# A change to a kernel

A Trainium2 kernel in raw Bass. Each change is traced through the code before it is run; then its result is given, and at the end why.

## The inputs

From the reference program:

~~~python
kernel_name = 'mk_gnn_preln_d1_gnn_r64_b75b6d'
_drawn_inputs = setup_inputs
def setup_inputs(seed: int=0):
    np.random.seed(seed)
    _w = jnp.asarray
    def _rec_inputs():
        import jax
        import jax.numpy as jnp
        _gk = jax.random.key(seed)
        x = -0.000202 + 1 * jax.random.normal(jax.random.fold_in(_gk, 1), (100000, 128), jnp.float32)
        src = jax.random.randint(jax.random.fold_in(_gk, 2), (50000,), 0, 100000, jnp.int32)
        dst = jax.random.randint(jax.random.fold_in(_gk, 3), (50000,), 0, 100000, jnp.int32)
        _o = jnp.argsort(dst, stable=True)
        src = src[_o]
        dst = dst[_o]
        edge_type_4 = jax.random.randint(jax.random.fold_in(_gk, 12), (50000,), 0, 4, jnp.int32)
        return (x, src, dst, edge_type_4)
    x, src, dst, edge_type_4 = _rec_inputs()
    def _L0_gnn_setup():
        import jax, jax.numpy as jnp
        import numpy as np
        N_NODES = 50000
        N_EDGES = 10000
        HIDDEN = 128
        EDGE_TYPES = 4
        key = jax.random.key(seed)
        ks = jax.random.split(key, 12)
        H, T = (HIDDEN, EDGE_TYPES)
        s1 = 1.0 / np.sqrt(2 * H)
        s2 = 1.0 / np.sqrt(H)
        return {'x': jax.random.normal(ks[0], (N_NODES, H), dtype=jnp.float32), 'edge_index': jax.random.randint(ks[1], (2, N_EDGES), 0, N_NODES, dtype=jnp.int64), 'edge_type': jax.random.randint(ks[2], (N_EDGES,), 0, T, dtype=jnp.int64), 'W1': jax.random.uniform(ks[3], (T, 2 * H, H), jnp.float32, -s1, s1), 'b1': jax.random.uniform(ks[4], (T, H), jnp.float32, -s1, s1), 'W2': jax.random.uniform(ks[5], (T, H, H), jnp.float32, -s2, s2), 'b2': jax.random.uniform(ks[6], (T, H), jnp.float32, -s2, s2), 'W_ih': jax.random.uniform(ks[7], (3 * H, H), jnp.float32, -s2, s2), 'W_hh': jax.random.uniform(ks[8], (3 * H, H), jnp.float32, -s2, s2), 'b_ih': jax.random.uniform(ks[9], (3 * H,), jnp.float32, -s2, s2), 'b_hh': jax.random.uniform(ks[10], (3 * H,), jnp.float32, -s2, s2)}
    _L0_gnn_all = _L0_gnn_setup()
    _L0_gnn_in = {k: v for k, v in _L0_gnn_all.items() if k in ('W1', 'b1', 'W2', 'b2', 'W_ih', 'W_hh', 'b_ih', 'b_hh')}
    del _L0_gnn_all
    return {'x': x, 'src': src, 'dst': dst, 'edge_type_4': edge_type_4, 'L0_gnn_W1': _L0_gnn_in['W1'], 'L0_gnn_b1': _L0_gnn_in['b1'], 'L0_gnn_W2': _L0_gnn_in['W2'], 'L0_gnn_b2': _L0_gnn_in['b2'], 'L0_gnn_W_ih': _L0_gnn_in['W_ih'], 'L0_gnn_W_hh': _L0_gnn_in['W_hh'], 'L0_gnn_b_ih': _L0_gnn_in['b_ih'], 'L0_gnn_b_hh': _L0_gnn_in['b_hh']}
def setup_inputs(seed=0):
    import zlib
    import numpy as np
    out = dict(_drawn_inputs(seed))
    spreads = {}
    factors = {'L0_gnn_b1': 27.024, 'L0_gnn_b2': 6.062, 'L0_gnn_b_hh': 4.909, 'L0_gnn_b_ih': 2.683}
    for name, (base, spread) in spreads.items():
        noise = np.random.default_rng([zlib.crc32(name.encode()), seed]).standard_normal(out[name].shape)
        drawn = base * np.exp(spread * noise) if base else spread * noise
        out[name] = jnp.asarray(drawn.astype(out[name].dtype))
    for name, factor in factors.items():
        out[name] = (out[name] * factor).astype(out[name].dtype)
    return out
~~~

## The kernel

This version passes the check below. Parts that the changes do not touch are left out, as marked.

~~~python
from contextlib import ExitStack
import concourse.bass as bass
from concourse import mybir
F32 = mybir.dt.float32
F32R = mybir.dt.float32r
I32 = mybir.dt.int32
ALU = mybir.AluOpType
ACT = mybir.ActivationFunctionType
AX_X = mybir.AxisListType.X
P = 128
D = 128
TYPES = 4
TILES = 4
GROUP = TILES * P
# ... lines 15 to 23 left out
TAG = 2 * D
UNROLL = 8
HEAD = 64
LAG = 20
# ... lines 28 to 34 stand in the diff
SPAN = (1 << 12) - 1
WRITE_FROM = 16
WRITE_EVERY = 4
WRITE_HEAD = 112
# ... lines 39 to 44 stand in the diff
    return not isinstance(value, int) or value > 0
def within(g, count):
    return not isinstance(g, int) or 0 <= g < count
def uses(g, slot, ring, inc):
    return (g - slot) * (inc // ring) + inc
# ... lines 50 to 57 left out
def gnn_layer(nc, x, edge_rows, dst_cols, dst_flat, types, W1, b1, W2, b2, WihT, WhhT, b_ih, b_hh, out):
    NODES = x.shape[0]
    NG = groups_of(NODES)
    EG = edge_rows.shape[1]
    ECOLS = EG * TILES
    EROWS = ECOLS * P
    SEGMENTS = -(-ECOLS // P)
# ... lines 65 to 69 left out
    WRITES = SEGMENTS * TYPES * 2 * len(PIECES)
    lists = nc.dram_tensor("lists", (JUNK + WRITES * P * LONGEST, 2), I32, kind="Internal").ap()
    DENSE = TYPES * CAP
    MROWS = DENSE + NG * GROUP
# ... lines 74 to 79 stand in the diff
            return ctx.enter_context(nc.sbuf_tensor(name, shape, dt))
        def sem(name):
            return ctx.enter_context(nc.semaphore(name))
        iota_i = sb("iota_i", [P, HALF], I32)
        iota = sb("iota", [P, HALF])
        part_i = sb("part_i", [P, 1], I32)
        part = sb("part", [P, 1])
        ident = sb("ident", [P, P])
        base_i = sb("base_i", [P, 2 * NG], I32)
# ... lines 89 to 111 left out
        list_rows = sb("list_rows", [P, SEGMENTS, len(PIECES), 2, TYPES], I32)
# ... lines 113 to 115 left out
        bound = sb("bound", [P, 4])
        rank_i = sb("rank_i", [P, 4], I32)
# ... lines 118 to 140 left out
        e_msg = sb("e_msg", [P, UNROLL, 2, 260], F32R)
        bn = sb("bn", [P, 2, LN_COLS, 3])
        half_var = sb("half_var", [P, LN_COLS])
        three_halves = sb("three_halves", [P, LN_COLS])
        root = sb("root", [P, LN_COLS])
        root2 = sb("root2", [P, LN_COLS])
        root_t = sb("root_t", [P, LN_COLS])
        root_u = sb("root_u", [P, LN_COLS])
        rstd = sb("rstd", [P, 2, LN_COLS])
# ... lines 150 to 161 left out
        n_t = sb("n_t", [P, 2, GROUP])
        n_n = sb("n_n", [P, 2, GROUP])
# ... lines 164 to 169 left out
        type_rows = borrow(n_t[:], 0, GROUP).bitcast(I32).rearrange("p (k c) -> p k c", k=TILES)
        type_rows_f = borrow(n_t[:], GROUP, GROUP).rearrange("p (k c) -> p k c", k=TILES)
        edge_cols = borrow(n_n[:], 0, 2 * ECOLS).bitcast(I32).rearrange("p (g k) -> p g k", k=2 * TILES)
        place, type_cols = (borrow(n_zc[:], at, ECOLS) for at in (0, ECOLS))
        spread_rows = borrow(n_xh[:], ECOLS, TYPES * CAP * 2 // P).bitcast(I32)
        passed = n_x[:].rearrange("p r w -> p (r w)")[:, 0:SEGMENTS * 4 * P].rearrange(
# ... lines 176 to 183 stand in the diff
        descends = borrow(n_zc[:], 0, ECOLS)
        b2_two, b2_hi, b2_lo, b2_parts = (
            e_msg[:].rearrange("p r t w -> p (r t w)")[:, at * TYPES * D:(at + 1) * TYPES * D] for at in range(4))
        b2_two, b2_parts = b2_two.bitcast(F32), b2_parts.bitcast(F32)
        ends = n_d[:].rearrange("p r w -> p (r w)").bitcast(I32).rearrange("p (k e c) -> p k e c", k=SEGMENTS, e=2)
        keys = borrow(n_out[:], 0, 2 * SEGMENTS * P).bitcast(I32).rearrange("p (k s c) -> p k s c", k=SEGMENTS, s=2)
        masks = n_sel[:].rearrange("p r k w -> p (r k w)").rearrange("p (k t c) -> p k t c", k=SEGMENTS, t=TYPES)
        pick_in = borrow(n_h[:], 0, 2 * P).rearrange("p (s c) -> p s c", s=2)
        tops, heights = (borrow(n_h[:], at * P, 2 * LONGEST).rearrange("p (s n) -> p s n", s=2) for at in (2, 3))
        forward, levels = (borrow(n_h[:], at * P, 2 * LONGEST).bitcast(I32).rearrange("p (s n) -> p s n", s=2)
                           for at in (4, 5))
        key_rise = borrow(n_h[:], 6 * P, P)
        key_level = borrow(n_h[:], 7 * P, P).bitcast(I32)
        early = e_msg[:].rearrange("p r t w -> p (r t w)")[:, UNROLL // 2 * 520:].bitcast(F32)
        picks_0 = early[:, 0:4 * P].bitcast(I32).rearrange("p (t s w) -> p t s w", t=TYPES, s=2)
        real, kind_rows = early[:, 6 * P:7 * P], early[:, 7 * P:8 * P]
        spare_i, spare = early[:, 8 * P:9 * P].bitcast(I32), early[:, 9 * P:10 * P]
        rows_work = early[:, 10 * P:11 * P]
        src_f = early[:, 11 * P:11 * P + ECOLS]
        ROW_COLS = 2 * len(PIECES) * TYPES
        spare_rows_i = spare_i[:, 0:SEGMENTS * ROW_COLS].rearrange("p (k z s t) -> p k z s t", k=SEGMENTS, z=len(PIECES), s=2)
        spare_rows = spare[:, 0:SEGMENTS * ROW_COLS].rearrange("p (k z s t) -> p k z s t", k=SEGMENTS, z=len(PIECES), s=2)
        list_base_i = spare_i[:, SEGMENTS * ROW_COLS:SEGMENTS * ROW_COLS + TYPES]
        list_base = spare[:, SEGMENTS * ROW_COLS:SEGMENTS * ROW_COLS + TYPES]
        first_row = rows_work[:, 0:TYPES]
        over = rows_work[:, TYPES:TYPES + len(PIECES) * TYPES].rearrange("p (z t) -> p z t", z=len(PIECES))
        chosen = rows_work[:, 16:16 + len(PIECES) * TYPES].rearrange("p (z t) -> p z t", z=len(PIECES))
        found_here = rows_work[:, 96:96 + TYPES]
        target = rows_work[:, 32:32 + ROW_COLS].rearrange("p (z s t) -> p z s t", z=len(PIECES), s=2)
# ... lines 213 to 215 left out
        counted = sb("counted", [P, SEGMENTS, TYPES + 1])
# ... lines 217 to 257 left out
        s_counted = sem("s_counted")
        s_based = sem("s_based")
        s_rowed = sem("s_rowed")
# ... lines 261 to 266 stand in the diff
        s_starts_two = sem("s_starts_two")
        s_odd = sem("s_odd")
        s_odd_summed = sem("s_odd_summed")
# ... lines 270 to 302 left out
        l_left = [sem(f"l_left{n}") for n in range(2)]
        l_listed = [[sem(f"l_listed{k}_{pair_}") for pair_ in range(2)] for k in range(SEGMENTS)]
# ... lines 305 to 308 left out
        ln_seeded = sem("ln_seeded")
        ln_ops = sem("ln_ops")
        ln_rooted = sem("ln_rooted")
# ... lines 312 to 314 left out
        e_normed = sem("e_normed")
# ... lines 316 to 357 left out
        def unit_rows(table, q, pair_):
            two = table[2 * pair_ * CAP:2 * (pair_ + 1) * CAP, :].rearrange("(t c) w -> c t w", t=2)
            return two[bass.ds((q - pair_) * (P // 2), P), :, :]
        def segment_of(q):
            return min(SEGMENTS - 1, -(-(q // 2 + 1 + MARGIN) // (P // TILES)) - 1)
        seg_rows = [min(P, ECOLS - k * P) for k in range(SEGMENTS)]
        @block.sync
        def _(sp):
            def load_segment(k):
                rows = slice(0, seg_rows[k])
                flat = slice(k * P * P, k * P * P + seg_rows[k] * P)
                sp.dma_start(type_rows[rows, k, :], types[0, flat].rearrange("(c p) -> c p", p=P)).then_inc(s_rows[k], 16)
                sp.dma_start(ends[rows, k, 1, :], dst_flat[flat].rearrange("(c p) -> c p", p=P)).then_inc(s_rows[k], 16)
            load_segment(0)
            sp.dma_start(edge_cols, edge_rows).then_inc(s_edges, 16)
# ... lines 373 to 378 stand in the diff
            sp.dma_start(w2[:], W2.rearrange("t p o -> p t o")).then_inc(s_weights, 16)
            sp.dma_start(wih[:], WihT).then_inc(s_weights, 16)
            sp.dma_start(whh[:], WhhT).then_inc(s_weights, 16)
# ... lines 382 to 384 left out
            sp.dma_start(b2_two[:], b2.rearrange("(a t) o -> a (t o)", a=1).to_broadcast([P, TYPES * D])
                         ).then_inc(s_weights, 16)
            def load_rows(q, m):
# ... lines 388 to 394 stand in the diff
            for n in range(2):
                sp.dma_start(pairs[:, n, :], dst_flat[n:n + EROWS].rearrange("(p c) -> p c", p=P)
                             ).then_inc(s_pairs, 16)
            def starts_and_general(i):
# ... lines 399 to 407 left out
                if i == GENERAL_STEP:
                    sp.wait_ge(s_general, 1)
                    with sp.If(sp.value_load(general[:], min_val=0, max_val=1) > 0):
# ... lines 411 to 415 left out
                        with sp.Fori(0, NODE_TILES) as n:
                            sp.dma_start(node_sums[bass.ds(n * P, P), :], g_zero).then_inc(g_cleared, 16)
                        sp.dma_start(node_sums[NG * GROUP:NG * GROUP + P, :], g_zero).then_inc(g_cleared, 16)
                        sp.wait_ge(g_scattered, 16 * ECOLS)
                        sp.dma_start(g_row_in, node_sums[0:P, :]).then_inc(g_loaded, 16)
                        with sp.Fori(0, NODE_TILES) as n:
# ... lines 422 to 425 left out
                            sp.dma_start(g_row_in, node_sums[bass.ds(n * P + P, P), :]).then_inc(g_loaded, 16)
                        sp.wait_ge(g_starts, 1)
                    sp.wait_ge(s_starts, 16)
            def step(i, m):
# ... lines 430 to 437 left out
                if isinstance(i, int) and i == LIST_HEAD - 1:
                    for k in range(segment_of(q) + 1, SEGMENTS):
                        for pair_ in range(2):
                            wait_listed(k, pair_)
# ... lines 442 to 471 left out
        def _(pool):
            G = nc.gpsimd
            G.iota(iota_i[:], pattern=[[1, HALF]], base=0, channel_multiplier=0)
            G.iota(part_i[:], pattern=[[0, 1]], base=0, channel_multiplier=1)
            G.iota(spread_rows.rearrange("p (a n k) -> p a n k", a=3, k=2), pattern=[[0, 3], [1, TYPES * CAP // P // 3], [0, 2]],
                   base=0, channel_multiplier=0).then_inc(s_spread, 1)
            G.iota(spare_i[:, 0:SEGMENTS * ROW_COLS], pattern=[[P * LONGEST, SEGMENTS * ROW_COLS]], base=JUNK,
                   channel_multiplier=LONGEST)
            G.iota(list_base_i, pattern=[[CAP, TYPES]], base=0, channel_multiplier=0)
            G.iota(base_i[:], pattern=[[HALF, 2 * NG]], base=0, channel_multiplier=0)
            G.iota(bound_i[:], pattern=[[HALF, 4]], base=0, channel_multiplier=4 * HALF)
            G.iota(limit_i[:], pattern=[[0, 16]], base=(AHEAD + 1) // 2 * P, channel_multiplier=P)
            G.iota(bound_line_i, pattern=[[HALF, 4 * P]], base=0, channel_multiplier=0)
            G.memset(three_halves[:], 1.5)
            G.memset(g_power[:], -0.5).then_inc(s_iota, 1)
            def write_half(h):
                job, side = h // 2, h % 2
# ... lines 489 to 495 stand in the diff
                                         source[:, at:at + 2 * size], None).then_inc(written, 16)
            def wait_half(h):
                job, side = h // 2, h % 2
# ... lines 499 to 505 stand in the diff
                    for t in range(2):
                        G.indirect_dma_start(e_x[:, s, 2 * end + t, :], None, x,
                                             bass.IndirectOffsetOnAxis(ap=rows_now[:, s, t, end:end + 1], axis=0)
                                             ).then_inc(e_gathered[s], 16)
            def transfers_may_start(turn):
                pool.wait_ge(l_gated, turn)
                G.tensor_tensor(gate_word[:, 0:1], g_power[0:1, 0:1], g_power[0:1, 0:1], ALU.add).then_inc(l_gated, 1)
            def general_sums():
                pool.wait_ge(s_general, 1)
                with pool.If(pool.value_load(general[:], min_val=0, max_val=1) > 0):
                    pool.wait_ge(g_cleared, 16 * (NODE_TILES + 1))
                    G.tensor_tensor(gate_word[:, 1:2], g_power[0:1, 0:1], g_power[0:1, 0:1], ALU.add).then_inc(g_gated, 1)
                    with pool.Fori(0, ECOLS) as c:
                        pool.wait_ge(g_indexed, c + 1)
                        pool.wait_ge(g_gated, 3 * c + 1)
                        G.tensor_tensor(gate_word[:, 1:2], g_power[0:1, 0:1], g_power[0:1, 0:1], ALU.add).then_inc(g_gated, 1)
                        for end in range(2):
                            G.indirect_dma_start(g_x[:, end, :], None, x,
                                                 bass.IndirectOffsetOnAxis(ap=g_idx[:, end:end + 1], axis=0)
                                                 ).then_inc(g_xed, 16)
                        G.indirect_dma_start(g_sum, None, node_sums,
                                             bass.IndirectOffsetOnAxis(ap=g_idx[:, 2:3], axis=0)).then_inc(g_fetched, 16)
                        pool.wait_ge(g_vared, c + 1)
                        G.tensor_tensor(g_rstd[:], g_var[:], g_power[:], ALU.pow).then_inc(g_rooted, 1)
                        pool.wait_ge(g_summed, c + 1)
                        pool.wait_ge(g_gated, 3 * c + 2)
                        G.tensor_tensor(gate_word[:, 1:2], g_power[0:1, 0:1], g_power[0:1, 0:1], ALU.add).then_inc(g_gated, 1)
                        G.indirect_dma_start(node_sums, bass.IndirectOffsetOnAxis(ap=g_idx[:, 2:3], axis=0),
                                             g_sum, None).then_inc(g_scattered, 16)
                        pool.wait_ge(g_scattered, 16 * c + 16)
                        pool.wait_ge(g_gated, 3 * c + 3)
                        G.tensor_tensor(gate_word[:, 1:2], g_power[0:1, 0:1], g_power[0:1, 0:1], ALU.add).then_inc(g_gated, 1)
# ... lines 538 to 546 stand in the diff
                if not within(g, NG):
                    return
                if isinstance(g, int) and g == 0:
                    pool.wait_ge(s_bases, 1)
                pool.wait_ge(n_windowed[s], uses(g, s, 4, 128))
                if due(g - 1):
                    pool.wait_ge(n_seled, g - 1)
                G.tensor_tensor(n_rel[:, s % 2, :].rearrange("p (h k) -> p h k", h=2),
                                n_win[:, s, :, TAG].bitcast(F32).rearrange("p (h k) -> p h k", h=2),
                                base[:, bass.ds(2 * g, 2)].unsqueeze(2).to_broadcast([P, 2, 2]), ALU.add).then_inc(n_reled, 1)
            def inverse_roots(i, m):
# ... lines 558 to 569 stand in the diff
                    linked(G.tensor_tensor(root_u[:], root_t[:], half_var[:], ALU.mult))
                    linked(G.tensor_tensor(root_t[:], three_halves[:], root_u[:], ALU.subtract), 1 if new is not None else 2)
                    if new is not None:
                        linked(G.tensor_tensor(new[:], root_t[:], old[:], ALU.mult))
                if due(first - 4):
                    pool.wait_ge(e_normed, first - 4)
                if due(first - LAG + 5):
                    pool.wait_ge(n_normed, first - LAG + 5)
                G.tensor_tensor(rstd[:, slot, :], root_t[:], root[:], ALU.mult).then_inc(ln_rooted, 4)
            def half_of(i):
                if not isinstance(i, int) or i < WRITE_FROM or (i - WRITE_FROM) % WRITE_EVERY:
# ... lines 581 to 583 left out
            def step(i, m):
                h = half_of(i)
                if within(i, UNITS):
                    pool.wait_ge(l_loaded[m % UNROLL], uses(i, m % UNROLL, UNROLL, 16))
                    if due(i - 7):
                        pool.wait_ge(e_normed, i - 7)
                if h is not None:
# ... lines 591 to 593 left out
                transfers_may_start(i + 1 + 2 * TYPES)
# ... lines 595 to 598 left out
                if within(i, UNITS):
                    gather(i, m, (1,))
                if h is not None:
                    write_half(h)
# ... lines 603 to 613 stand in the diff
        @block.vector
        def _(dve):
            V = nc.vector
            chain = [0]
            def link(ins):
                chain[0] += 1
                ins.then_inc(s_prep, 1)
                dve.wait_ge(s_prep, chain[0])
            def begin():
                V.memset(counted[:], 0.0)
# ... lines 624 to 640 left out
            def count_segment(k):
# ... lines 642 to 651 left out
                V.tensor_copy(counted_r[:, k, :], counted[:, k, :]).then_inc(s_counted, 1)
# ... lines 653 to 655 left out
            def key_segment(k):
# ... lines 657 to 660 left out
                link(V.tensor_scalar(key_top[rows, k:k + 1], first_f[rows, k:k + 1],
                                     float(SPAN + (KEY_ONE >> VALUE_BITS)), float(1 << VALUE_BITS), ALU.add, ALU.mult))
                link(V.tensor_scalar(key_rise[rows, :], ends[rows, k, 1, :], -float(1 << VALUE_BITS), key_top[rows, k:k + 1],
                                     ALU.mult, ALU.add))
                V.tensor_scalar(key_level[rows, :], key_rise[rows, :], float(KEY_ONE),
                                float(KEY_ONE + (SPAN << VALUE_BITS)), ALU.max, ALU.min)
# ... lines 667 to 669 left out
                link(V.tensor_tensor(keys[rows, k, 1, :], keys[rows, k, 0, :],
                                     turn_mask[rows, 1:2].to_broadcast([seg_rows[k], P]), ALU.bitwise_xor))
            def row_segment(k):
                rows = slice(0, seg_rows[k])
                n = seg_rows[k]
                dve.wait_ge(s_based, k + 1)
                link(V.scalar_tensor_tensor(out=found_here[rows, :], in0=bank[2][rows, k * TYPES:(k + 1) * TYPES],
# ... lines 677 to 695 stand in the diff
                out = (picks_0[rows, t] if k == 0 else picks[rows, job - TYPES]).rearrange("p s (n e) -> p s n e", e=2)
                def after(n):
                    dve.wait_ge(s_pick, PICK_OPS * job + n)
                V.tensor_tensor(pick_in[rows], keys[rows, k].bitcast(F32),
                                masks[rows, k, t, :].bitcast(F32).unsqueeze(1).to_broadcast([seg_rows[k], 2, P]), ALU.mult
                                ).then_inc(s_pick, 1)
                after(1)
                for n in range(LONGEST // 8):
# ... lines 704 to 729 left out
                for side in range(2):
                    turned = heights[rows, side, ::-1] if side else heights[rows, side, :]
                    V.tensor_scalar(out[:, side, :, 1], turned, float(NODES - 1), 0.0, ALU.min, ALU.max).then_inc(s_pick, 1)
# ... lines 733 to 738 left out
            def type_edges():
# ... lines 740 to 746 left out
                V.tensor_copy(type_cols, bank[0][:, 0:ECOLS]).then_inc(g_type_rows, 1)
                dve.wait_ge(g_type_rows, 2)
                for t in range(TYPES):
                    V.tensor_scalar(place, type_cols, float(t), None, ALU.is_equal).then_inc(g_type_rows, 1)
                    dve.wait_ge(g_type_rows, 3 + 2 * t)
                    V.scalar_tensor_tensor(out=is_type[:, t, :], in0=dst_f[:], scalar=float(NODES), in1=place,
                                           op0=ALU.is_lt, op1=ALU.mult).then_inc(g_type_rows, 1)
                    dve.wait_ge(g_type_rows, 4 + 2 * t)
            def prepare_weights():
# ... lines 756 to 763 left out
                V.scalar_tensor_tensor(out=b2_rows[:], in0=b2_lo[:].bitcast(F32), scalar=row_is[:, 1:2],
                                       in1=b2_parts[:], op0=ALU.mult, op1=ALU.add).then_inc(s_edges_ready, 1)
                link(V.tensor_tensor(bsum[:], bih[:], bhh[:], ALU.add))
                V.tensor_scalar(bneg[:], bsum[:], -1.0, None, ALU.mult).then_inc(s_gates_ready, 1)
                V.tensor_scalar(base[:], base_i[:], -1.0, None, ALU.mult).then_inc(s_bases, 1)
            def rank_bounds():
                V.tensor_copy(bound[:], bound_i[:])
                link(V.tensor_copy(bound_line, bound_line_i))
                for k in range(SEGMENTS):
                    rows = slice(0, seg_rows[k])
                    ins = V.tensor_scalar(passed[rows, k, :], bound_line[rows, :], last_f[rows, k:k + 1], None, ALU.is_gt)
# ... lines 775 to 777 left out
                V.tensor_scalar(rank_i[:], ranked[:, :, TYPES], float(ECOLS - 1), None, ALU.min).then_inc(s_rank_i, 1)
            def list_totals():
                link(V.tensor_copy(listed[:], bank[3][:, 64:64 + SEGMENTS * TYPES].rearrange("p (k t) -> p k t", k=SEGMENTS)))
# ... lines 781 to 791 stand in the diff
                                                in1=count[:, :, t], op0=ALU.add, op1=ALU.add))
                V.tensor_copy(starts_i[:], starts_f[:].rearrange("p b t -> p (b t)")).then_inc(s_starts_i, 1)
            def check_inputs():
                dve.wait_ge(s_pairs, 32)
# ... lines 796 to 812 stand in the diff
                link(V.tensor_reduce(odd[:, 7:8], far_end[:], AX_X, ALU.add))
                totals = listed[:, SEGMENTS - 1, :]
                link(V.tensor_scalar(odd_some[:, 0:4], totals, float(WIN), None, ALU.is_lt))
                link(V.tensor_scalar(odd_some[:, 4:8], totals, float(CAP - WIN), None, ALU.is_gt))
                link(V.tensor_reduce(odd[:, 2:3], odd_some[:, 0:8], AX_X, ALU.add))
                dve.wait_ge(s_starts_two, 32)
                link(V.tensor_tensor(odd_some[0:BP, :], starts_two[:, 1, :], starts_two[:, 0, :], ALU.subtract))
                link(V.tensor_scalar(odd_some[0:BP, :], odd_some[0:BP, :], float(WIN), None, ALU.is_gt))
                link(V.tensor_reduce(odd[0:BP, 3:4], odd_some[0:BP, :], AX_X, ALU.add))
                link(V.tensor_scalar(limit[:], limit_i[:], float(CAP), float(-WIN), ALU.min, ALU.add))
                limits = limit[:].rearrange("p (b t) -> p b t", t=TYPES)
                late = odd_some[:].rearrange("p (b t) -> p b t", t=TYPES)
                for t in range(TYPES):
                    ins = V.scalar_tensor_tensor(out=late[0:BP, :, t], in0=limits[0:BP, :, t], scalar=float(t * CAP),
                                                 in1=starts_f[0:BP, :, t], op0=ALU.add, op1=ALU.is_lt)
# ... lines 828 to 831 left out
                V.tensor_scalar(general[:], bank[BT[0]][0:1, 0:1], 0.5, None, ALU.is_gt).then_inc(s_general, 1)
            def general_sums():
                dve.wait_ge(s_general, 1)
                with dve.If(dve.value_load(general[:], min_val=0, max_val=1) > 0):
                    type_edges()
                    V.memset(g_zero, 0.0).then_inc(g_blank, 1)
                    with dve.Fori(0, ECOLS) as c:
# ... lines 839 to 842 left out
                        V.tensor_copy(g_idx[:, 2:3], dst_i[:, bass.ds(c, 1)]).then_inc(g_indexed, 1)
# ... lines 844 to 848 left out
                        V.tensor_scalar(g_spread, ones128[:], g_dst[:], None, ALU.mult).then_inc(g_spreaded, 1)
# ... lines 850 to 854 left out
                        V.scalar_tensor_tensor(out=g_shift[:], in0=g_mv[:, :, 0], scalar=-1.0, in1=g_rstd[:],
                                               op0=ALU.mult, op1=ALU.mult).then_inc(g_ops, 1)
# ... lines 857 to 870 left out
                        V.tensor_scalar(g_msg, bank[2][:, 0:D], g_types[:, 0:1], None, ALU.mult).then_inc(g_messaged, 1)
# ... lines 872 to 887 left out
                    with dve.Fori(0, NODE_TILES) as n:
# ... lines 889 to 892 left out
                        V.tensor_scalar(g_tag[:], g_tag[:], float(P), None, ALU.add).then_inc(g_blank, 1)
                        dve.wait_ge(g_blank, 2 * n + 4)
                        V.tensor_tensor(g_row_out[:, D:2 * D].bitcast(F32R), g_row_in, g_row_out[:, 0:D],
                                        ALU.subtract).then_inc(g_split, 1)
# ... lines 897 to 910 left out
            def node_stats(g, m, batch_m):
                s, r, slot = m % UNROLL, batch_m % 4, batch_m % UNROLL // 4
                tail = isinstance(g, int) and g == NG - 1
                dve.wait_ge(n_loaded[s], uses(g, s, UNROLL, 16) + (16 * (len(parts) - 1) if tail else 0))
                for k in range(0, TILES, 2):
                    last = tile_pair_stats(slot, 8 * r + 4 + k,
                                           n_x[:, s, k * D:(k + 2) * D].rearrange("p (t d) -> p t d", t=2))
                return last
            def ln_part(i, m, place):
                third = m % 4
                first = i - third - 4
                if third == 3 or not within(first, LN_END):
                    return
                slot = (m - third - 4) % UNROLL // 4
                if (third, place) == (0, 5):
                    dve.wait_ge(n_stats, min(i, LN_LAST) if isinstance(i, int) else i)
                    if due(first):
                        dve.wait_ge(ln_rooted, first)
                    V.tensor_scalar(half_var[:], bn[:, slot, :, 2], 0.5 / D, 0.5 * EPS, ALU.mult, ALU.add
                                    ).then_inc(ln_vared, 4)
                elif (third, place) == (0, 7):
# ... lines 932 to 937 stand in the diff
                                           op0=ALU.mult, op1=ALU.mult).then_inc(ln_shifted, 4)
            def step(i, m):
                g, s = i - LAG - 2, (m - LAG - 2) % 4
                if within(g, NG):
                    dve.wait_ge(n_back, g + 1)
                    if due(g - 3):
                        dve.wait_ge(n_stored[s], uses(g - 4, s, 4, 16))
                    V.tensor_tensor(n_out[:, s, :], n_xh[:, s, :], bank[BHN][:], ALU.subtract).then_inc(n_outed, 1)
                q, s = i - 10, (m - 10) % UNROLL
                if within(q, UNITS):
                    dve.wait_ge(e_high, q + 1)
                    V.tensor_tensor(e_msg[:, s, :, D:2 * D],
                                    bank[BE1][:, message_part].rearrange("p (t d) -> p t d", t=2),
                                    e_msg[:, s, :, 0:D].bitcast(F32), ALU.subtract).then_inc(e_low, 1)
# ... lines 952 to 965 left out
                if within(g, NG):
# ... lines 967 to 970 left out
                    V.scalar_tensor_tensor(out=bank[BIN][:], in0=bank[BHN][:], scalar=bhh[:, 2:3], in1=n_r[:, s, :],
                                           op0=ALU.add, op1=ALU.mult).then_inc(n_ted, 1)
# ... lines 973 to 978 left out
                if within(g, NG):
                    dve.wait_ge(n_hhi, g + 1)
                    V.tensor_tensor(n_h_lo[:, s % 2, :], bank[BT[s % 2]][:], n_h_hi[:, s % 2, :].bitcast(F32),
                                    ALU.subtract).then_inc(n_hlo, 1)
                ln_part(i, m, 4)
                if within(g, NG):
                    dve.wait_ge(n_ahi, g + 1)
                    V.tensor_tensor(n_a_lo[:, s % 2, :], bank[BA][:], n_a_hi[:, s % 2, :].bitcast(F32),
                                    ALU.subtract).then_inc(n_alo, 1)
# ... lines 988 to 998 left out
                if within(g, NG):
                    dve.wait_ge(n_ned, g + 1)
                    V.tensor_tensor(n_d[:, s, :], bank[BT[s]][:], n_n[:, s, :], ALU.subtract).then_inc(n_ded, 1)
                ln_part(i, m, 6)
                if within(g, NG):
# ... lines 1004 to 1007 left out
                    V.tensor_tensor(n_e[:, s, :], n_d[:, s, :], n_zc[:, s, :], ALU.mult).then_inc(n_eed, 1)
# ... lines 1009 to 1040 left out
        def _(act):
# ... lines 1042 to 1049 left out
            def normalise_edges(i, m, tiles):
# ... lines 1051 to 1053 left out
                slot, col = wait_norm(i, m)
# ... lines 1055 to 1059 left out
                if 3 in tiles:
                    last.then_inc(e_normed, 1)
            def normalise_nodes(i, m, tiles):
# ... lines 1063 to 1065 left out
                slot, col = wait_norm(i, m)
# ... lines 1067 to 1110 left out
            def step(i, m):
# ... lines 1112 to 1139 left out
                if within(q, UNITS):
# ... lines 1141 to 1143 left out
                    for t in range(2):
                        cols = slice(t * P, (t + 1) * P)
                        kind = 2 * ((m - 9) % 2) + t
# ... lines 1147 to 1150 left out
                if within(g, NG):
# ... lines 1152 to 1154 left out
                    A.activation(n_n[:, s, :], bank[BIN][:], ACT.Tanh, bias=bih[:, 2:3]).then_inc(n_ned, 1)
# ... lines 1156 to 1171 left out
        def _(pe):
# ... lines 1173 to 1240 left out
            def step(i, m):
# ... lines 1242 to 1254 left out
                if within(q, UNITS):
                    pe.wait_ge(e_normed, q + 1)
# ... lines 1257 to 1281 left out
                if within(q, UNITS):
# ... lines 1283 to 1285 left out
                    for t in range(2):
                        o = bank[BE1][:, t * P:(t + 1) * P]
                        kind = 2 * ((m - 9) % 2) + t
# ... lines 1289 to 1298 left out
                if within(q, UNITS):
                    pe.wait_ge(e_relued, q + 1)
                    first = 2 * ((m - 9) % 2)
# ... lines 1302 to 1324 left out
def kernel(**inputs):
# ... lines 1326 to 1328 left out
    src, dst, types = (np.asarray(inputs[n]) for n in ("src", "dst", "edge_type_4"))
# ... lines 1330 to 1358 left out
~~~

## The check

Each version is built for the chip and then run in the instruction-level simulator with its race detector on. The run must end, and the outputs must be finite and agree with the reference within bounds. A version can fail by a data race, a semaphore race, a deadlock, NaN or inf, wrong values, a read of memory that it has not written, or a refusal by the build. The simulator fills memory that was never written with NaN and refuses most reads of bytes that still belong to an earlier tile.

## Change 1, to the kernel above

~~~diff
--- before.py
+++ after.py
@@ -28,7 +28,9 @@
 AHEAD = 7
 MARGIN = 5
 PIECES = (32, 16, 8)
+FIRST_PIECES = (26, 13)
 LONGEST = PIECES[0]
+FIRST_HALVES = (0, 2, 1, 4, 3, 6, 5, 7)
 VALUE_BITS = 17
 KEY_ONE = 1 << 29
 PICK_OPS = 22
@@ -39,6 +41,11 @@
 LIST_HEAD = 128
 LN_COLS = 32
 LN_ROOTS = 12
+VECTOR_ROOTS = 16
+def pieces_of(k):
+    return FIRST_PIECES if k == 0 else PIECES
+def left_writes(job):
+    return sum(len(pieces_of(n // TYPES)) for n in range(job % 2, job + 1, 2))
 def groups_of(rows):
     return -(-rows // GROUP)
 def due(value):
@@ -74,6 +81,7 @@
     messages = nc.dram_tensor("messages", (MROWS, PITCH), F32, kind="Internal").ap()
     node_sums = nc.dram_tensor("node_sums", (NG * GROUP + P, D), F32, kind="Internal").ap()
     starts_dram = nc.dram_tensor("starts", (P * 16,), I32, kind="Internal").ap()
+    ends_types = nc.dram_tensor("ends_types", (ECOLS, 2, P), I32, kind="Internal").ap()
     ctx = ExitStack()
     with ctx:
         def sb(name, shape, dt=F32):
@@ -176,8 +184,8 @@
             "p (k b) -> p k b", k=SEGMENTS)
         bound_line_i = borrow(n_x[:], SEGMENTS * 4 * P, 4 * P).bitcast(I32)
         bound_line = borrow(n_x[:], (SEGMENTS + 1) * 4 * P, 4 * P)
-        found = n_t[:].rearrange("p r w -> p (r w)").bitcast(I32).rearrange("p (k b c) -> p k b c", k=2, b=4)
-        found_f = n_n[:].rearrange("p r w -> p (r w)").rearrange("p (k b c) -> p k b c", k=2, b=4)
+        found = n_t[:].rearrange("p r w -> p (r w)").bitcast(I32).rearrange("p (b k c) -> p b k c", b=4, k=2)
+        found_f = n_n[:].rearrange("p r w -> p (r w)").rearrange("p (b k c) -> p b k c", b=4, k=2)
         smaller = borrow(n_zc[:], 0, 4 * P).rearrange("p (b c) -> p b c", b=4)
         mine = borrow(n_zc[:], 4 * P, 4 * P).rearrange("p (b c) -> p b c", b=4)
         pairs = borrow(n_r[:], 0, 2 * ECOLS).bitcast(I32).rearrange("p (k c) -> p k c", k=2)
@@ -261,6 +269,7 @@
         s_pick = sem("s_pick")
         s_rank_i = sem("s_rank_i")
         s_found = sem("s_found")
+        s_table = sem("s_table")
         s_starts_i = sem("s_starts_i")
         s_starts_out = sem("s_starts_out")
         s_starts = sem("s_starts")
@@ -373,6 +382,8 @@
             for k in range(1, SEGMENTS):
                 load_segment(k)
             sp.dma_start(dst_i[:], dst_cols).then_inc(s_dst, 16)
+            sp.dma_start(ends_types[:, 0, :], dst_flat[0:EROWS].rearrange("(c p) -> c p", p=P)).then_inc(s_table, 16)
+            sp.dma_start(ends_types[:, 1, :], types[0, :].rearrange("(c p) -> c p", p=P)).then_inc(s_table, 16)
             sp.wait_ge(s_spread, 1)
             sp.dma_start(lists[0:TYPES * CAP, :].rearrange("(p c) k -> p (c k)", p=P), spread_rows).then_inc(s_padded, 16)
             sp.dma_start(w1[:], W1.rearrange("t (k p) o -> p t k o", p=P)).then_inc(s_weights, 16)
@@ -388,7 +399,7 @@
                 s = m % UNROLL
                 sp.dma_start(rows_now[:, s], unit_rows(lists, q, m % 2)).then_inc(l_loaded[s], 16)
             def wait_listed(k, pair_):
-                sp.wait_ge(l_listed[k][pair_], 2 * len(PIECES) * 16)
+                sp.wait_ge(l_listed[k][pair_], 2 * len(pieces_of(k)) * 16)
             for q in range(2):
                 wait_listed(0, q)
                 load_rows(q, q)
@@ -489,7 +500,7 @@
                 k, t = job // TYPES, job % TYPES
                 rows = slice(0, seg_rows[k])
                 source = (picks_0[rows, t, side, :] if k == 0 else picks[rows, job - TYPES, side, :])
-                for z, size in enumerate(PIECES):
+                for z, size in enumerate(pieces_of(k)):
                     at = 2 * (LONGEST - size) if side else 0
                     written = l_listed[k][t // 2] if side else l_left[job % 2]
                     G.indirect_dma_start(lists, bass.IndirectOffsetOnAxis(ap=list_rows[rows, k, z, side, t:t + 1], axis=0),
@@ -499,7 +510,7 @@
                 pool.wait_ge(s_pick, PICK_OPS * (job + 1))
                 pool.wait_ge(s_rowed, 1 if job < TYPES else SEGMENTS)
                 if side:
-                    pool.wait_ge(l_left[job % 2], (job // 2 + 1) * len(PIECES) * 16)
+                    pool.wait_ge(l_left[job % 2], left_writes(job) * 16)
             def gather(q, m, ends_):
                 s = m % UNROLL
                 for end in ends_:
@@ -538,9 +549,9 @@
             pool.wait_ge(s_iota, 1)
             G.tensor_tensor(gate_word[:, 0:1], g_power[0:1, 0:1], g_power[0:1, 0:1], ALU.add).then_inc(l_gated, 1)
             pool.wait_ge(s_padded, 16)
-            for h in range(2 * TYPES):
+            for turn, h in enumerate(FIRST_HALVES):
                 wait_half(h)
-                transfers_may_start(h + 1)
+                transfers_may_start(turn + 1)
                 write_half(h)
             def relative_tags(g, m):
                 s = m % 4
@@ -558,12 +569,14 @@
                 first = i - 5
                 if m % 4 != 1 or not within(first, LN_END):
                     return
+                if isinstance(first, int) and first < VECTOR_ROOTS:
+                    return
                 slot = (m - 5) % UNROLL // 4
                 made = [0]
                 def linked(ins, count=1):
                     made[0] += count
                     ins.then_inc(ln_ops, count)
-                    pool.wait_ge(ln_ops, first * (LN_ROOTS // 4) + made[0])
+                    pool.wait_ge(ln_ops, (first - VECTOR_ROOTS) * (LN_ROOTS // 4) + made[0])
                 pool.wait_ge(ln_seeded, first + 4)
                 for old, new in ((root, root2), (root2, root), (root, None)):
                     linked(G.tensor_tensor(root_t[:], old[:], old[:], ALU.mult))
@@ -603,11 +616,11 @@
                 inverse_roots(i, m)
                 if isinstance(i, int) and i == 3:
                     pool.wait_ge(s_rank_i, 1)
+                    pool.wait_ge(s_table, 32)
                     for b in range(4):
-                        for k, table in enumerate((dst_flat[0:EROWS], types[0, :])):
-                            G.indirect_dma_start(found[:, k, b, :], None, table.rearrange("(c p) -> c p", p=P),
-                                                 bass.IndirectOffsetOnAxis(ap=rank_i[:, b:b + 1], axis=0)
-                                                 ).then_inc(s_found, 16)
+                        G.indirect_dma_start(found[:, b].rearrange("p k c -> p (k c)"), None,
+                                             ends_types.rearrange("c k p -> c (k p)"),
+                                             bass.IndirectOffsetOnAxis(ap=rank_i[:, b:b + 1], axis=0)).then_inc(s_found, 16)
                 if isinstance(i, int) and i == GENERAL_STEP:
                     general_sums()
             pipeline(nc, pool, LAST, LOOP_END, step, WRITE_HEAD)
@@ -677,19 +690,22 @@
                                             scalar=float(max(P * (k * P // TILES - MARGIN), 0)),
                                             in1=counted[rows, k, 0:TYPES], op0=ALU.is_ge, op1=ALU.mult))
                 V.tensor_tensor(first_row[rows, :], bank[2][rows, k * TYPES:(k + 1) * TYPES], list_base[rows, :], ALU.add)
-                for z, size in enumerate(PIECES):
+                for z, size in enumerate(pieces_of(k)):
                     ins = V.tensor_scalar(over[rows, z, :], found_here[rows, :], float(size), None, ALU.is_ge)
                 link(ins)
-                for z, size in enumerate(PIECES):
+                for z, size in enumerate(pieces_of(k)):
                     V.scalar_tensor_tensor(out=chosen[rows, z, :], in0=found_here[rows, :], scalar=float(2 * size),
                                            in1=over[rows, z, :], op0=ALU.is_le if z == 0 else ALU.is_lt, op1=ALU.mult)
                     V.scalar_tensor_tensor(out=target[rows, z, 1, :], in0=found_here[rows, :], scalar=-float(size),
                                            in1=first_row[rows, :], op0=ALU.add, op1=ALU.add)
-                link(V.tensor_copy(target[rows, :, 0, :], first_row[rows, :].unsqueeze(1).to_broadcast([n, len(PIECES), TYPES])))
-                link(V.tensor_tensor(target[rows], target[rows], spare_rows[rows, k], ALU.subtract))
-                link(V.tensor_tensor(target[rows], target[rows],
-                                     chosen[rows].unsqueeze(2).to_broadcast([n, len(PIECES), 2, TYPES]), ALU.mult))
-                V.tensor_tensor(list_rows[rows, k], target[rows], spare_rows[rows, k], ALU.add).then_inc(s_rowed, 1)
+                nz = len(pieces_of(k))
+                link(V.tensor_copy(target[rows, 0:nz, 0, :],
+                                   first_row[rows, :].unsqueeze(1).to_broadcast([n, nz, TYPES])))
+                link(V.tensor_tensor(target[rows, 0:nz], target[rows, 0:nz], spare_rows[rows, k, 0:nz], ALU.subtract))
+                link(V.tensor_tensor(target[rows, 0:nz], target[rows, 0:nz],
+                                     chosen[rows, 0:nz].unsqueeze(2).to_broadcast([n, nz, 2, TYPES]), ALU.mult))
+                V.tensor_tensor(list_rows[rows, k, 0:nz], target[rows, 0:nz], spare_rows[rows, k, 0:nz], ALU.add
+                                ).then_inc(s_rowed, 1)
             def pick_job(job):
                 k, t = job // TYPES, job % TYPES
                 rows = slice(0, seg_rows[k])
@@ -781,11 +797,11 @@
                 for k in range(1, SEGMENTS):
                     link(V.tensor_tensor(listed[:, k, :], listed[:, k, :], listed[:, k - 1, :], ALU.add))
             def find_starts():
-                dve.wait_ge(s_found, 16 * 8)
+                dve.wait_ge(s_found, 16 * 4)
                 link(V.tensor_copy(found_f, found))
-                link(V.tensor_tensor(smaller, found_f[:, 0], bound[:].unsqueeze(2).to_broadcast([P, 4, P]), ALU.is_lt))
+                link(V.tensor_tensor(smaller, found_f[:, :, 0], bound[:].unsqueeze(2).to_broadcast([P, 4, P]), ALU.is_lt))
                 for t in range(TYPES):
-                    link(V.scalar_tensor_tensor(out=mine, in0=found_f[:, 1], scalar=float(t), in1=smaller,
+                    link(V.scalar_tensor_tensor(out=mine, in0=found_f[:, :, 1], scalar=float(t), in1=smaller,
                                                 op0=ALU.is_equal, op1=ALU.mult))
                     link(V.tensor_reduce(count[:, :, t:t + 1].rearrange("p b a -> p (b a)"), mine, AX_X, ALU.add))
                     link(V.scalar_tensor_tensor(out=starts_f[:, :, t], in0=ranked[:, :, t], scalar=float(t * CAP),
@@ -796,17 +812,19 @@
                 link(V.tensor_tensor(descends, pairs[:, 0, :], pairs[:, 1, :], ALU.is_gt))
                 V.tensor_reduce(odd[:, 0:1], descends, AX_X, ALU.add)
                 list_totals()
-                counts = counted[:, :, 0:TYPES]
                 sizes = sized[:].rearrange("p (k t) -> p k t", k=SEGMENTS)
                 for k in range(SEGMENTS - 1):
                     link(V.tensor_scalar(short[:, k, :], listed[:, SEGMENTS - 1, :],
                                          float(P * ((k + 1) * P // TILES - MARGIN)), None, ALU.min))
                 link(V.tensor_tensor(short[:], listed[:, 0:SEGMENTS - 1, :], short[:], ALU.is_lt))
                 V.tensor_reduce(odd[:, 1:2], short[:].rearrange("p k t -> p (k t)"), AX_X, ALU.add)
-                link(V.tensor_scalar(sizes, counts, float(2 * LONGEST), None, ALU.is_gt))
+                V.tensor_scalar(sizes[:, 0, :], counted[:, 0, 0:TYPES], float(2 * FIRST_PIECES[0]), None, ALU.is_gt)
+                link(V.tensor_scalar(sizes[:, 1:, :], counted[:, 1:, 0:TYPES], float(2 * LONGEST), None, ALU.is_gt))
                 link(V.tensor_reduce(odd[:, 5:6], sized[:], AX_X, ALU.add))
-                link(V.scalar_tensor_tensor(out=sizes, in0=counts, scalar=float(PIECES[-1]), in1=counts,
-                                            op0=ALU.is_lt, op1=ALU.mult))
+                V.scalar_tensor_tensor(out=sizes[:, 0, :], in0=counted[:, 0, 0:TYPES], scalar=float(FIRST_PIECES[-1]),
+                                       in1=counted[:, 0, 0:TYPES], op0=ALU.is_lt, op1=ALU.mult)
+                link(V.scalar_tensor_tensor(out=sizes[:, 1:, :], in0=counted[:, 1:, 0:TYPES], scalar=float(PIECES[-1]),
+                                            in1=counted[:, 1:, 0:TYPES], op0=ALU.is_lt, op1=ALU.mult))
                 link(V.tensor_reduce(odd[:, 6:7], sized[:], AX_X, ALU.add))
                 link(V.tensor_tensor(far_end[:], last_f[:], first_f[:], ALU.subtract))
                 link(V.tensor_scalar(far_end[:], far_end[:], float(SPAN), None, ALU.is_gt))
@@ -932,6 +950,17 @@
                     dve.wait_ge(ln_vared, first + 4)
                     V.tensor_scalar(root[:].bitcast(I32), half_var[:].bitcast(I32), -0.5, float(RSQRT_SEED - (1 << 22)),
                                     ALU.mult, ALU.add).then_inc(ln_seeded, 4)
+                    if isinstance(first, int) and first < VECTOR_ROOTS:
+                        dve.wait_ge(ln_seeded, first + 4)
+                        for old, new in ((root, root2), (root2, root), (root, None)):
+                            link(V.tensor_tensor(root_t[:], old[:], old[:], ALU.mult))
+                            link(V.tensor_tensor(root_u[:], root_t[:], half_var[:], ALU.mult))
+                            link(V.tensor_scalar(root_t[:], root_u[:], -1.0, 1.5, ALU.mult, ALU.add))
+                            if new is not None:
+                                link(V.tensor_tensor(new[:], root_t[:], old[:], ALU.mult))
+                        if due(first - 4):
+                            dve.wait_ge(e_normed, first - 4)
+                        V.tensor_tensor(rstd[:, slot, :], root_t[:], root[:], ALU.mult).then_inc(ln_rooted, 4)
                 elif (third, place) == (2, 3):
                     dve.wait_ge(ln_rooted, first + 4)
                     V.scalar_tensor_tensor(out=shift[:, slot, :], in0=bn[:, slot, :, 1], scalar=-1.0, in1=rstd[:, slot, :],
~~~

### Trace

1. Hunks in order.
- Constants: `FIRST_PIECES = (26, 13)`, `FIRST_HALVES`, `VECTOR_ROOTS = 16`, `pieces_of`, `left_writes`.
- New DRAM tensor `ends_types` (ECOLS, 2, P).
- `found` (n_t) and `found_f` (n_n) go from (k b c) to (b k c).
- New semaphore `s_table`, with two SP DMAs that fill the table.
- `wait_listed`, `write_half` and `wait_half` count pieces per segment.
- Pool issues the first eight halves in a new order.
- Pool skips root batches below 16, and the `ln_ops` base shifts.
- Step 3 issues four gathers instead of eight.
- `row_segment` works on `0:nz`.
- `find_starts` waits for 64 and reads the new layout.
- `check_inputs` splits its size tests.
- `ln_part` computes early roots on the Vector engine.

2. Sizes: 50000 edges give EG=98, ECOLS=392, SEGMENTS=4 and `seg_rows` 128, 128, 128, 8. Does (26, 13) cover every accepted count? For z=0, `over` is count>=26 and `chosen` needs <=52. For z=1 it is >=13 and <26. The two are exclusive. A count c of 26 to 52 is covered by rows 0..25 and c-26..c-1; 13 to 25 by 0..12 and c-13..c-1. Anything above 52, or below 13 and nonzero, is caught by the split tests `float(2 * FIRST_PIECES[0])` and `float(FIRST_PIECES[-1])`, which raise `general`. A row of 128 edges over four types averages 32 with deviation near 4.9, so both limits lie about four deviations away. The flag would rarely rise, and it selects the general path.

3. Source slices: the right side has `at = 2*(32-26) = 12`, slice 12:64; size 13 gives 38:64. The left side gives 0:52 and 0:26. All stay inside 64 elements, and the reversed right heights put the last entries at the end. Destination start c-size matches. Spare targets are P*LONGEST rows apart per piece and LONGEST apart per partition, and 26 fits in 32.

4. Unwritten bytes: `list_rows[rows, 0, 2]` is no longer written. Its printed reader, `write_half`, enumerates `pieces_of(0)`, so z is 0 or 1. `over`, `chosen` and `target` at z=2 are likewise unread for k=0, because every operand is cut to `0:nz`. Broadcast shapes are [n,2,4] and [n,2,2,4], equal on both sides.

5. Half order: 0, 2, 1, 4, 3, 6, 5, 7 means job0 left, job1 left, job0 right, job2 left, job1 right, job3 left, job2 right, job3 right. Can an `l_left` wait be met by the wrong increments?
- h=1 waits `l_left[0]` >= 32; only job0 left has been issued there.
- h=3 waits `l_left[1]` >= 32; job3 left comes later.
- h=5 waits `l_left[0]` >= 64, jobs 0 and 2.
- h=7 waits `l_left[1]` >= 64, jobs 1 and 3.

Each total equals everything issued so far. Job 4 gives left_writes 2+2+3=7, so 112, which matches. Jobs in flight together have different types, hence different CAP regions. Left and right of one job may overlap in `lists`, but the left wait separates them.

6. `l_listed[0][pair_]`: two right halves of two pieces give 64, and `2 * 2 * 16` is 64. For k>=1 it is 96, with three pieces. The gate uses `turn + 1`, so 1 to 8; the loop continues at `i + 1 + 2 * TYPES` = 9 for i=0. The new order waits for at most one job earlier than before: h=2 needs `s_pick` 44, which the Vector engine reaches without a printed dependence on h=1.

7. Table: both SP DMAs add 16 to `s_table`, and Pool waits 32 before gathering. The Trainium skill's DMA page says that a full increment means that the data has landed, and two full increments make 32, so neither copy can be missing. The destination [392,128] matches `dst_flat[0:EROWS]`. The length of `types` is set in unprinted lines; `load_segment` already reads through ECOLS*P. All of it is I32, so there is no cast on the HWDGE queue.

8. Gather: `found[:, b]` is 256 contiguous words, and the table row is (k p) = 256 words, ends first. Four times 256 fills n_t's 1024. Four increments reach 64, the new wait. `found_f[:, :, 0]` is [P,4,P] ends and `[:, :, 1]` types, consistent with the table. `rank_i` is capped at ECOLS-1, and Pool still waits on `s_rank_i`.

9. Root split: Vector runs place 7 at i=4, 8, 12, 16, so first=0, 4, 8, 12. Pool would act at i=5, 9, 13, 17 for the same batches and returns. Pool's first batch is 16 at i=21, with base 0; its increments are 4+4+4=12. The next batch, 20, has base (20-16)*3=12. Correct.

10. Do two engines incrementing `ln_rooted` race? Vector makes 4, 8, 12, 16. Pool's first add needs `ln_seeded` >= 20. That seed follows Vector's own place 5 `wait_ge(ln_rooted, 16)`. The order is therefore fixed, and the same wait protects `root`, `root_t`, `root_u` and `half_var` at the handover.

11. Vector's same-engine hazards: the seed is followed by `wait_ge(ln_seeded, first + 4)`, and each of the 11 intermediate operations goes through `link`. The last product signals `ln_rooted`, which the shift and the next `half_var` await. This matters because the Trainium skill's Vector page says DRAIN does not protect a same-engine read after write. `-u + 1.5` equals the old subtraction.

12. `rstd` reuse: first=8 waits `e_normed` >= 4 and first=12 waits >= 8. The dropped node wait has value first-15, at most -3, so it was never due. Can the earlier Vector wait deadlock? At i=12 Vector has passed `e_high` >= 3 and next requires `e_high` >= 4 at i=13, which itself needs unit 3 normed. Unit 3 needs the shift from i=6. No printed input of it comes from Vector after place 7 of i=12.

13. Pool lost `ln_seeded` waits at i=5 to 17. Its gathers into `e_x` keep `wait_ge(e_normed, i - 7)`, the list writes keep `s_pick` and `s_rowed`, and `relative_tags` keeps its own waits. Whether an unprinted first use of an `e_x` slot leaned on the removed waits cannot be settled. The total semaphore count with `s_table` is also unprinted, against the 256 on the core, of which some are reserved.

14. Split size tests: the k=0 write and the linked 1: write are disjoint in `sized`, both precede the linked reduction, and the linked instruction is the later one on a strict FIFO engine. Pads in `counted` were zeroed by the memset.

15. Weighing: no printed line yields a fault. The riskiest new access is the shared root scratch with the dual incrementing of `ln_rooted`, closed by `dve.wait_ge(ln_rooted, first)` ahead of the seed that Pool awaits. Remaining doubt lies in the hidden ordering of early Pool steps and in the semaphore count. The forecast is a pass.

Verdict before the run: it passes the check (chance of passing: 82 in 100).

### Result

The version passed the check. It also gave the right result on a Trainium2 chip.

## Why change 1 passed

A near version read memory that it had not written, or went out of bounds:

~~~text
RuntimeError: Attempt to read data for sbuf tensor e_msg (id: 64) accessed memory that's partially uninitialized
~~~

From that version to this one:

~~~diff
--- before.py
+++ after.py
@@ -699,9 +699,12 @@
                     V.scalar_tensor_tensor(out=target[rows, z, 1, :], in0=found_here[rows, :], scalar=-float(size),
                                            in1=first_row[rows, :], op0=ALU.add, op1=ALU.add)
-                link(V.tensor_copy(target[rows, :, 0, :], first_row[rows, :].unsqueeze(1).to_broadcast([n, len(PIECES), TYPES])))
-                link(V.tensor_tensor(target[rows], target[rows], spare_rows[rows, k], ALU.subtract))
-                link(V.tensor_tensor(target[rows], target[rows],
-                                     chosen[rows].unsqueeze(2).to_broadcast([n, len(PIECES), 2, TYPES]), ALU.mult))
-                V.tensor_tensor(list_rows[rows, k], target[rows], spare_rows[rows, k], ALU.add).then_inc(s_rowed, 1)
+                nz = len(pieces_of(k))
+                link(V.tensor_copy(target[rows, 0:nz, 0, :],
+                                   first_row[rows, :].unsqueeze(1).to_broadcast([n, nz, TYPES])))
+                link(V.tensor_tensor(target[rows, 0:nz], target[rows, 0:nz], spare_rows[rows, k, 0:nz], ALU.subtract))
+                link(V.tensor_tensor(target[rows, 0:nz], target[rows, 0:nz],
+                                     chosen[rows, 0:nz].unsqueeze(2).to_broadcast([n, nz, 2, TYPES]), ALU.mult))
+                V.tensor_tensor(list_rows[rows, k, 0:nz], target[rows, 0:nz], spare_rows[rows, k, 0:nz], ALU.add
+                                ).then_inc(s_rowed, 1)
             def pick_job(job):
                 k, t = job // TYPES, job % TYPES
~~~

`FIRST_PIECES = (26, 13)` has two entries, while `PIECES`, and therefore the shape of `target` and `chosen`, has three. For k = 0 the loops over `pieces_of(k)` write only z = 0 and 1. In the near version the copy filled `target[rows, :, 0, :]` for all three z, but `target[rows, 2, 1, :]` (columns 52 to 55 of `rows_work`) and `chosen[rows, 2, :]` (columns 24 to 27) had no writer before segment 0 used them.

The full-width subtract into `target[rows]` would then read the missing target columns, and the multiply the missing `chosen` columns. Both lie in `e_msg` through `early`. That matches "e_msg ... partially uninitialized". The message names no instruction, so the subtract as first reader is likely.

The rule, from the task's statement of the checker and from the message, is that for most reads, those of the Vector instructions here included, bytes must be written before an instruction reads them. Here `nz = len(pieces_of(k))` cuts the copy, subtract, multiply and final add to `0:nz`, so every operand column has a writer. `list_rows[rows, 0, 2]` stays unwritten, but `write_half` also enumerates `pieces_of(k)` and takes only z = 0 and 1 for segment 0.

The trace in hindsight. The forecast was right. Step 4 decided it: it found z = 2 unwritten for k = 0, named `list_rows`, `over`, `chosen` and `target`, and closed each with `0:nz` or with the enumeration in `write_half`. Step 15 ranked the shared root scratch as riskiest; the near run points instead to the slots of step 4. The recounts hold: 32, 32, 64, 64 and 112 for `l_left`, 64 and 96 for `l_listed`, four gathers making 64, and 12 increments per Pool root batch. Step 13 left two doubts on unprinted lines, the early `e_x` ordering and the number of semaphores. The passing check settles both for the simulator and the build, and the chip run gave the right result.

To carry over. When a change shortens a per-segment list while its scratch tiles keep the old length, compare the range that the writing loops cover with the range of every whole-tile read, and do it for the first segment, whose missing slots no earlier pass has filled.
